# A change to a kernel

A Trainium2 kernel in raw Bass. Each change is traced through the code before it is run; then its result is given, and at the end why.

## The inputs

The reference program's inputs, by name, type and shape:

~~~text
L0_attn_x: float32 [8, 512, 128]
L0_attn_w_qkv: float32 [128, 3072]
L0_attn_w_out: float32 [1024, 128]
L0_attn_b_out: float32 [128]
L0_attn_ln_gamma: float32 [128]
L0_attn_ln_beta: float32 [128]
L0_ffn_gate_w: float32 [8, 128]
L0_ffn_w_up: float32 [8, 256, 128]
L0_ffn_w_down: float32 [8, 128, 256]
L0_ffn_expert_bias: float32 [8]
L1_attn_W_qkv: float32 [128, 3072]
L1_attn_b_qkv: float32 [3072]
L1_attn_W_out: float32 [1024, 128]
L1_attn_b_out: float32 [128]
L1_ffn_router_w: float32 [8, 128]
L1_ffn_wg: float32 [8, 128, 512]
L1_ffn_wu: float32 [8, 128, 512]
L1_ffn_wd: float32 [8, 512, 128]
~~~

## The kernel

This version passes the check below. Parts that the changes do not touch are left out, as marked.

~~~python
import numpy as np
import concourse.bass as bass
from concourse import mybir
from contextlib import ExitStack
P = 128
DIM = 128
BATCHES = 8
SEQ = 512
TILES_B = SEQ // P
TILES = BATCHES * TILES_B
INNER = 1024
GROUPS = INNER // P
N_GROUPS = BATCHES * GROUPS
EXPERTS = 8
TOP_K = 2
# ... lines 16 to 18 left out
CAP = int(1.25 * BATCHES * SEQ / EXPERTS)
SLOTS = EXPERTS * CAP
SLOT_TILES = CAP // P
SLOT_ROWS = SLOTS // P
# ... lines 23 to 30 left out
WHEN = (
    dict(project=(-0.11, 0.70), maxima=(0.98, 1.84), rows=(1.95, 1.95), probs=(2.25, 3.17), last=(3.25, 3.37),
         mix=(3.94, 4.55), out=(4.53, 5.01), ahead=(-2.31, -0.91), finish=(4.91, 4.91), settle=(5.57, 5.86)),
    dict(rows=(1.82, 1.82), queries=(0.75, 0.75), keys=(0.80, 0.80), values=(1.01, 1.01), maxima=(1.04, 1.48),
         probs=(3.03, 3.47), last=(3.43, 4.05), sums=(4.38, 4.38), mix=(4.38, 4.83), out=(4.93, 4.97),
         ahead=(-1.52, 0.45), route=(5.03, 10.53), ranks=(9.80, 10.86), keep=(10.00, 10.00)))
EXPERT_ROUNDS = 1.6
# ... lines 38 to 42 left out
C_IDENT = 0
C_BELOW = C_IDENT + P
# ... lines 45 to 47 left out
C_COUNT = C_SAME + P
C_ROW = C_COUNT + P
C_SHARE = C_ROW + 1
C_EMPTY = C_SHARE + 1
# ... lines 52 to 57 stand in the diff
    c[:, C_BELOW:C_LOWER] = (np.triu(np.ones((P, P)), 1) - 1) / P
    c[:, C_LOWER:C_SLOT0] = np.tril(np.ones((EXPERTS, EXPERTS)), -1).reshape(-1)
    c[:, C_SLOT0:C_SAME] = np.arange(EXPERTS) * SLOT_TILES + 1
    c[:, C_SAME:C_COUNT] = REACHED * np.tile(np.eye(EXPERTS), (PER_ROW, PER_ROW))
# ... lines 62 to 64 left out
    c[:, C_EMPTY:] = TILES * P + np.arange(P)[:, None] + P * (np.arange(SLOT_ROWS) % SLOT_TILES)
    return c
def program_order():
# ... lines 68 to 77 left out
        events.sort(key=lambda e: e[:2])
        order.extend((part, *at) for _, _, part, at in events)
        streams.clear()
    def experts0(s, at, routed):
# ... lines 82 to 84 left out
        for b in range(BATCHES):
            here = at + b * EXPERT_ROUNDS
            step = EXPERT_ROUNDS / (2 * EXPERTS)
            first = here - step if b == 0 else here
# ... lines 89 to 146 left out
class Ring:
# ... lines 148 to 163 left out
    def give(self, key):
        self.busy.remove(self.at[key])
# ... lines 166 to 172 left out
    def wait_ge(self, semaphore, value):
        if self.seen.get(semaphore.name, 0) < value:
            self.queue.wait_ge(semaphore, value)
            self.seen[semaphore.name] = value
class Plan:
# ... lines 178 to 187 left out
        self.fills, count = {}, dict.fromkeys(range(8), 0)
# ... lines 189 to 214 left out
    def route(self, s, b):
        return self.scored(("r", s, b))
    def ahead(self, l, b):
        yield from self.normalise(("a", l, b))
        yield
# ... lines 220 to 267 left out
    def sums(self, l, n):
# ... lines 269 to 290 left out
        for _ in range(8):
# ... lines 292 to 307 left out
    def experts1(self, s):
# ... lines 309 to 314 left out
        for key in (("place", s, 0), ("room", s), ("place", s, 1)):
# ... lines 316 to 339 left out
def build(nc, x, w_qkv0, w_out0, b_out0, gamma0, beta0, gate0, up0, down0, bias0,
# ... lines 341 to 344 left out
    u32 = mybir.dt.uint32
# ... lines 346 to 349 left out
    T_, S_, V_, G_, Y_ = nc.tensor, nc.scalar, nc.vector, nc.gpsimd, nc.sync
# ... lines 351 to 353 left out
    with ExitStack() as ctx:
        def sb(name, shape, dt=fp32):
            return ctx.enter_context(nc.sbuf_tensor(name, shape, dt))
        def sem(name):
            return ctx.enter_context(nc.semaphore(name))
        def sems(name, n):
            return [sem(f"{name}{i}") for i in range(n)]
        X = sb("X", [P, TILES, DIM])
        cst = sb("cst", [P, C_WIDTH])
        ident = cst[:, C_IDENT:C_BELOW]
# ... lines 364 to 367 left out
        count = cst[:, C_COUNT:C_ROW]
# ... lines 369 to 404 left out
        N_STACK = 3
        stack = [sb(f"stack{i}", [P, 2, 4, SEQ], f32r) for i in range(N_STACK)]
# ... lines 407 to 409 left out
        N_VALUES = 4
# ... lines 411 to 420 left out
        ARENA = 80 * 256
# ... lines 422 to 437 left out
        carve = Carve(ARENA - GROUPS * SEQ)
# ... lines 439 to 446 left out
        for at in (3 * TILE, IDLE * TILE):
            carve = Carve(at)
            hid0.append([carve(2, SEQ) for _ in range(3)])
        prob, total, inverse, weighted, mixed = [], [], [], [], []
        for l, heads in enumerate(HEADS):
            carve = Carve()
            prob.append([carve(heads, SEQ) for _ in range(N_PROB[l])])
            total.append([carve(heads, SEQ) for _ in range(2)])
            if l == 0:
                inverse.extend(carve(SEQ) for _ in range(2))
            weighted.append([carve(SEQ) for _ in range(2)])
            mixed.append(carve(GROUPS, SEQ))
        x_cols_low = [rounded(f"x_cols_low{i}", arena_at + 4 * (carve.at + i * SEQ), SEQ) for i in range(3)]
        qkv_high_at = ARENA - (TILES + TILES_B) * EXPERTS - 3 * INNER
        assert carve.at + 3 * SEQ <= qkv_high_at
        qkv_high = rounded("qkv_high", arena_at + 4 * qkv_high_at, 3 * INNER)
        COPIES = ((0, QH, KH), (32, QL, KH), (64, QH, KL))
# ... lines 464 to 469 stand in the diff
            return flat.rearrange(f"p ({names}) -> p {names}", **dict(zip("abcd", shape)))
        STEP = 16
        PAIRS = TOP_K * TILES // 2
        carve = Carve()
        w_by_expert = carve(EXPERTS, TILES)
        flags, upto = carve_bf16(2, EXPERTS, TILES), carve_bf16(2, EXPERTS, TILES)
        going_on = carve_bf16(EXPERTS, TILES)
        fits, placed, code = (carve(EXPERTS, TILES) for _ in range(3))
        weight_t = carve(TILES * EXPERTS)
        reach = carve(TILES * EXPERTS)
        cand, met, missed = (carve(1) for _ in range(3))
        cnt, share_bf16 = (carve_bf16(2)[:, 0:1] for _ in range(2))
        slot0_bf16, minus_tiles = carve_bf16(EXPERTS), carve_bf16(2)[:, 0:1]
        same_bf16, below_bf16, all_bf16 = (carve_bf16(P) for _ in range(3))
        thr_wide = carve(P)
        code_k, idx = carve(2, TILES), carve(2, TILES)
        within, slot_row = carve_bf16(2, TILES), carve_bf16(2, TILES)
        tile_number = carve_bf16(PAIRS, 2)
        numbers = carve_bf16(P, 2)
        here = carve.at
        row_hot = carve_bf16(2, PAIRS * SLOT_ROWS, 2)
        within_hot = [carve_bf16(STEP // 2, P, 2) for _ in range(2)]
# ... lines 492 to 498 stand in the diff
        rows_out = [carve(SLOT_TILES, DIM) for _ in range(2)]
        assert carve.at <= ARENA - GROUPS * SEQ
        carve = Carve(ARENA - GROUPS * SEQ)
        wg, wu, wd = (carve(2, HID1) for _ in range(3))
        assert carve.at <= KEEP
# ... lines 504 to 512 stand in the diff
        filled = sems("filled", 8)
        released = sems("released", 8)
        weighed = sem("weighed")
        step_done = sem("step_done")
        constants_set = sem("constants_set")
        var_ready = sem("var_ready")
        x_low, up_low = sem("x_low"), sem("up_low")
        ones_set = sem("ones_set")
        weights_low = sem("weights_low")
        slot_weights = sem("slot_weights")
        searching = sem("searching")
        flagged = sem("flagged")
        rows_hot = sem("rows_hot")
        hot = sem("hot")
        routed = sem("routed")
        hot_used = sem("hot_used")
        high = sem("high")
        x_high, up_high = sem("x_high"), sem("up_high")
        squared = sem("squared")
        max_high = sem("max_high")
        spread = sem("spread")
        logits_exp = sem("logits_exp")
        tables = sem("tables")
        row_parts = sem("row_parts")
        rows_high = sem("rows_high")
        weights_high = sem("weights_high")
        normed = sem("normed")
        y_normed = sem("y_normed")
        inverted = sem("inverted")
        rstd_ready = sem("rstd_ready")
        summed = sem("summed")
        qkv_rounded = sem("qkv_rounded")
        qkv_split = sem("qkv_split")
        x_rounded = sem("x_rounded")
        got_consts, got_small = sem("got_consts"), sem("got_small")
        got_x = sems("got_x", BATCHES)
        got_up, got_down, got_qkv = sem("got_up"), sem("got_down"), sem("got_qkv")
        stacked = sems("stacked", N_STACK)
        max_rows = sems("max_rows", N_STACK)
        tokens_stored = sems("tokens_stored", 2)
        gate_up_in, down_in = sems("gate_up_in", 2), sems("down_in", 2)
# ... lines 554 to 560 stand in the diff
            return released[bank[key]], nth[key] + 1
        def free(key):
            return (released[bank[key]], nth[key]) if nth[key] else None
        def all_stacked(n):
# ... lines 565 to 567 left out
        def all_max_rows(l, n):
            slot = n % N_STACK
            before_l = sum(32 for m in range(N_GROUPS) if m % N_STACK == slot) if l else 0
            return max_rows[slot], before_l + 32 * (1 + l) * (n // N_STACK + 1)
# ... lines 572 to 576 left out
        for key, slot in plan.xn.at.items():
            if key[0] == "r":
                stores[key] = 16 * (sum(plan.xn.at[k] == slot for k in stores) + 1)
        def tokens_sent(key):
            return tokens_stored[plan.xn.at[key]], stores[key]
        def all_tokens_sent(s):
            return [max((tokens_sent(k) for k in stores if k[1] <= s and plan.xn.at[k] == slot), key=lambda e: e[1])
# ... lines 584 to 591 stand in the diff
            return OUT_EPS if key[0] == "y" else LN_EPS
        def standardised(key):
            return (y_normed, key[1] + 1) if key[0] == "y" else (normed, plan.xn.number[key] + 1)
        def last_value(l, b):
            return written(("v", l, b * GROUPS + GROUPS - 1))
        def xt_free(key):
            if key[0] == "a":
                return [last_value(*key[1:])]
            if key[0] == "f":
                return [written(("logit", key)), (x_low, key[1] * BATCHES + key[2] + 1)]
            return [written(("logit", key))]
        def divided(l, n):
            return read(("dn" if l else "back", l, n))
        def last_of_slot(n_slots, slot):
# ... lines 606 to 608 left out
        def stack_free(l, n):
            slot = n % N_STACK
# ... lines 611 to 626 left out
        def _(queue):
# ... lines 628 to 646 left out
            def logits(key, weights):
                i = plan.xt.at[key]
                pe.wait_ge(*read(("norm", key)))
# ... lines 650 to 662 left out
            def route(s, b):
# ... lines 664 to 669 left out
            def ahead(l, b):
                yield
                yield
                turn_rows_of(("a", l, b))
                yield
            def compute0(s, b):
                def up(b, e):
                    halves_x = stack[X_STACK[s]][:, b % 2, 0:2, :]
                    for c in range(2):
                        col = (e * 2 + c) * P
                        pe.wait_ge(up_low, s * UP0 // SEQ + col // SEQ + 1)
                        pe.wait_ge(x_low, s * BATCHES + b + 1)
# ... lines 682 to 684 left out
                def down(e):
                    h = hid0[s][(b * EXPERTS + e) % 3]
                    pe.wait_ge(squared, ((s * BATCHES + b) * EXPERTS + e) * 2 + 2)
# ... lines 688 to 704 left out
            def project(l, n):
# ... lines 706 to 711 left out
                pe.wait_ge(*read(("norm", ("a", l, b))))
# ... lines 713 to 746 left out
            def maxima(l, n):
                if l == 0:
# ... lines 749 to 751 left out
                    for i in range(HEADS[l] * TILES_B):
                        h, qt = divmod(i, TILES_B)
                        bk, done = place(("score", l, n, i))
                        product(bk, st, 0, h, slice(qt * P, (qt + 1) * P), 96).then_inc(done, 1)
                        yield
                else:
                    hv = split[l][n % len(split[l])]
                    for w in "qk":
                        pe.wait_ge(*read((w, l, n)))
# ... lines 761 to 767 left out
            def rows_of_maxima(l, n):
                n_top = HEADS[l] * TILES_B
                pe.wait_ge(*read(("score", l, n, n_top - 1)))
                bk, done = place(("top", l, n))
                T_.matmul(bk[0:TOP_WIDTH, 0:P], top[n % 2][:, :], ident, is_transpose=True).then_inc(done, 1)
                yield
            def weigh(l, n, kt):
                width = WIDTH[l]
                pe.wait_ge(*read(("prob", l, n, kt, HEADS[l] - 1)))
                pe.wait_ge(*read(("v", l, n | l)))
# ... lines 778 to 822 left out
            def mix(l, n):
# ... lines 824 to 827 left out
                pe.wait_ge(*read(("dn", l, n)))
# ... lines 829 to 857 left out
            def search(s):
                pe.wait_ge(routed, (s + 1) * BATCHES)
                bk, done = place(("weights", s))
                per_row = P // EXPERTS
                turn(bk, [W[:, i * per_row:(i + 1) * per_row, :].rearrange("p t e -> p (t e)")
                          for i in range(TILES // per_row)]).then_inc(done, 1)
# ... lines 864 to 871 left out
                T_.matmul(bk[:, 0:P], thr_wide, ident, is_transpose=True).then_inc(done, 1)
# ... lines 873 to 907 left out
            def turn_gathered(s, e):
                i = e % 2
                pe.wait_ge(*experts_in(rows_ready, s, e, 16 * SLOT_TILES))
                for part, (lo, hi) in enumerate(((0, 4), (4, SLOT_TILES))):
                    bk, done = place(("rows", s, e, part))
                    turn(bk, [rows_in[i][:, t, 0:DIM] for t in range(lo, hi)]).then_inc(done, 1)
            def experts1(s):
# ... lines 915 to 917 left out
                for e in range(EXPERTS):
# ... lines 919 to 921 left out
                    pe.wait_ge(*read(("rows", s, e, 1)))
# ... lines 923 to 934 left out
                    pe.wait_ge(*read(("wide", s, e, HID1 // P - 1, 1)))
# ... lines 936 to 948 left out
        def _(queue):
# ... lines 950 to 993 left out
            def prepare0(s, b):
# ... lines 995 to 997 left out
                act.wait_ge(*read(("norm", key)))
# ... lines 999 to 1002 left out
                S_.activation(stack[X_STACK[s]][:, g, 0, :], xT[plan.xt.at[key]][:, :], ACT.Copy).then_inc(x_high, 1)
                yield
                act.wait_ge(*written(("logit", key)))
                if b >= 2:
                    act.wait_ge(*read(("down", s, b - 2, EXPERTS - 1)))
                elif s:
                    act.wait_ge(*read(("down", 0, BATCHES - 2 + b, EXPERTS - 1)))
# ... lines 1010 to 1013 left out
            def route(s, b):
# ... lines 1015 to 1018 left out
                act.wait_ge(*read(("logit", ("r", s, b))))
                S_.activation(r_score[:, :, :], r_value[:, :, :], ACT.Exp).then_inc(logits_exp, 1)
                yield
            def ahead(l, b):
                yield from normalise(("a", l, b), b)
                fill_xt(("a", l, b))
                yield
            def compute0(s, b):
                def up(b, e):
                    n = (s * BATCHES + b) * EXPERTS + e
                    h = hid0[s][(b * EXPERTS + e) % 3]
                    for c in range(2):
                        key = ("up", s, b, e, c)
                        part = h[:, c, :]
                        if c == 0:
                            if b * EXPERTS + e >= 3:
                                act.wait_ge(*written(("down", s, *divmod(b * EXPERTS + e - 3, EXPERTS))))
# ... lines 1036 to 1041 left out
                        act.wait_ge(*read(key))
# ... lines 1043 to 1051 left out
            def project(l, n):
                b, g = divmod(n, GROUPS)
                hv = split[l][n % len(split[l])]
                for which, (w, hi) in enumerate((("q", QH), ("k", KH))):
# ... lines 1056 to 1058 left out
                    elif l:
                        act.wait_ge(*read(("narrow", 0, EXPERTS - 1, 1)))
# ... lines 1061 to 1074 left out
                if l:
                    pair, first = (n - n % 2) % N_VALUES, n % 2 * 2
# ... lines 1077 to 1127 left out
            def mix(l, n):
# ... lines 1129 to 1139 left out
                act.wait_ge(*read(("turned", l, n)))
# ... lines 1141 to 1144 left out
            def experts1(s):
# ... lines 1146 to 1157 left out
                def split_weights(e):
# ... lines 1159 to 1163 left out
                        act.wait_ge(*region_free(s))
                    for j, w in enumerate((wg, wu)):
                        S_.activation(stack[i][:, 0, 2 * j, :], w[:, i, :], ACT.Copy).then_inc(weights_high, 1)
                def make_tables():
# ... lines 1168 to 1180 stand in the diff
                make_tables()
                split_weights(0)
                act.wait_ge(rows_hot, s + 1)
                S_.activation(row_hot[:, 0, :, :], slot_hot, ACT.Copy, scale=row_number).then_inc(row_parts, 1)
                turn_gathered(0)
                for e in range(EXPERTS):
                    i = e % 2
                    for f in range(HID1 // P):
                        for half in range(2):
                            at = (e * HID1 // P + f) * 2 + half
                            key = ("gate", s, e, f, half)
                            if at >= 3:
                                old = divmod(at - 3, 2 * HID1 // P)
                                act.wait_ge(*read(("wide", s, old[0], *divmod(old[1], 2))))
# ... lines 1195 to 1203 left out
                    if e >= 2:
                        act.wait_ge(*all_scattered(s, e - 2))
# ... lines 1206 to 1218 left out
        def _(queue):
            dve = Engine(queue)
            counts = {}
            def tick(ins, semaphore=step_done):
                ins.then_inc(semaphore, 1)
                counts[semaphore.name] = counts.get(semaphore.name, 0) + 1
                return semaphore, counts[semaphore.name]
            def give(ins, key):
                ins.then_inc(released[bank[key]], 1)
                return read(key)
            x_done = [(got_x[b], 16) for b in range(BATCHES)]
            latest = {}
            def moments(key, sources):
# ... lines 1232 to 1235 left out
                for t in range(TILES_B):
                    dve.wait_ge(*st[t])
                    ins = V_.bn_aggr(mv[i][:, t, :], stats[i][:, t, :])
# ... lines 1239 to 1245 stand in the diff
                yield
            def ranks(value, rank):
                wide = [P, TILES_B, EXPERTS, EXPERTS]
                vj = value.unsqueeze(2).to_broadcast(wide)
                ve = value.unsqueeze(3).to_broadcast(wide)
# ... lines 1251 to 1257 left out
                c = tick(V_.tensor_tensor(equal[:, :, :, :], equal[:, :, :, :], lower.to_broadcast(wide), ALU.mult))
# ... lines 1259 to 1275 left out
            def prepare0(s, b):
# ... lines 1277 to 1279 left out
                dve.wait_ge(x_high, s * BATCHES + b + 1)
# ... lines 1281 to 1286 left out
                dve.wait_ge(*read(("logit", key)))
# ... lines 1288 to 1299 left out
            def compute0(s, b):
                weight = gate_weight[b % 2]
                def up(b, e):
                    at = b * EXPERTS + e
                    key = ("up", s, b, e, 1)
                    if at >= 3:
                        dve.wait_ge(*written(("down", s, *divmod(at - 3, EXPERTS))))
# ... lines 1307 to 1312 left out
                def down(e):
# ... lines 1314 to 1316 left out
                    dve.wait_ge(*x_done[b])
                    for t in range(TILES_B):
                        tile = b * TILES_B + t
                        ins = V_.scalar_tensor_tensor(
# ... lines 1321 to 1376 left out
            def mix(l, n):
# ... lines 1378 to 1400 left out
                dve.wait_ge(*read(("o", l, n)))
# ... lines 1402 to 1409 left out
            def row(r):
                return rows[:, r, :].unsqueeze(1).to_broadcast([P, TILES_B, DIM])
            def project_out(l, b):
                key, xb = ("out", l, b), X[:, b * TILES_B:(b + 1) * TILES_B, :]
                rows_b = psum[:, bank[key], :].rearrange("p (t d) -> p t d", t=TILES_B)
                for _ in range(8):
                    yield
                dve.wait_ge(got_small, 16 * N_SMALL)
                if l:
                    dve.wait_ge(*read(("fold",)))
                    dve.wait_ge(*written(key))
                    a = tick(V_.tensor_tensor(rows_b, rows_b, row(3), ALU.add))
                    dve.wait_ge(*a)
                    dve.wait_ge(*x_done[b])
                    x_done[b] = give(V_.tensor_tensor(xb, xb, rows_b, ALU.add), key)
# ... lines 1425 to 1430 stand in the diff
            def finish(b):
                dve.wait_ge(*latest["y"])
                moments(("y", b), [y[:, t, :] for t in range(TILES_B)])
                yield
            def settle(b):
                key, xb = ("settle", b), X[:, b * TILES_B:(b + 1) * TILES_B, :]
# ... lines 1437 to 1439 left out
                a = tick(V_.tensor_tensor(rows_b, rows_b, row(1), ALU.mult))
                dve.wait_ge(*a)
                a = tick(V_.tensor_tensor(rows_b, rows_b, row(2), ALU.add))
                dve.wait_ge(*a)
                dve.wait_ge(*x_done[b])
                x_done[b] = give(V_.tensor_tensor(xb, xb, rows_b, ALU.add), key)
                yield
            def ahead(l, b):
                key = ("a", l, b)
                yield from normalise(key, b)
                if l:
                    i = plan.xt.at[key]
                    dve.wait_ge(x_rounded, b + 1)
                    give(V_.tensor_tensor(x_cols_low[i][:, :], psum[:, bank["norm", key], :],
                                          x_cols_high[i][:, :].bitcast(fp32), ALU.subtract), ("norm", key))
                yield
# ... lines 1456 to 1468 left out
            def route(s, b):
                key, here = ("r", s, b), slice(b * TILES_B, (b + 1) * TILES_B)
# ... lines 1471 to 1477 left out
                if "route" in latest:
                    dve.wait_ge(*latest["route"])
# ... lines 1480 to 1485 left out
                dve.wait_ge(logits_exp, s * BATCHES + b + 1)
# ... lines 1487 to 1495 left out
                if s == 0:
                    dve.wait_ge(*read(("out", 0, BATCHES - 1)))
# ... lines 1498 to 1512 left out
                latest["route"] = tick(V_.tensor_tensor(W[:, here, :], value, r_inv[:, :].unsqueeze(2).to_broadcast(wide),
                                                        ALU.mult), routed)
                yield
            def bits(v):
                return v.bitcast(i32)
# ... lines 1518 to 1539 left out
            def positions(s):
# ... lines 1541 to 1601 left out
                tick(V_.tensor_tensor(row_hot[:, 1].rearrange("p (j r) x -> p j r x", j=PAIRS),
                                      slot_hot.rearrange("p (j r) x -> p j r x", j=PAIRS),
                                      by_pair(tile_number, PAIRS, SLOT_ROWS), ALU.mult))
                half = STEP // 2
                for i in range(blocks):
                    if i >= 2:
                        dve.wait_ge(hot_used, s * (blocks - 1) + i - 1)
                    tick(V_.tensor_tensor(within_hot[i % 2], numbers.unsqueeze(1).to_broadcast([P, half, P, 2]),
                                          by_pair(within_of[:, i * half:(i + 1) * half], half, P), ALU.is_equal), hot)
                key = ("tokens", s)
                dve.wait_ge(*written(key))
                tile_of = psum[:, bank[key], SLOT_ROWS:2 * SLOT_ROWS]
                a = tick(V_.scalar_tensor_tensor(out=empty, in0=tile_of, scalar=0.5, in1=empty_row,
                                                 op0=ALU.is_lt, op1=ALU.mult))
# ... lines 1616 to 1624 stand in the diff
                    flat = halves[i].rearrange("p a b -> p (a b)")
                    dve.wait_ge(*experts_in(rows_ready, s, e, 16 * SLOT_TILES))
                    tick(V_.tensor_scalar(slot_weight[:, e, :], rows_in[i][:, :, DIM + e], 0.5, None, ALU.mult),
                         slot_weights)
                    for part, (lo, hi) in enumerate(((0, 4), (4, SLOT_TILES))):
                        key = ("rows", s, e, part)
                        dve.wait_ge(rows_high, (s * EXPERTS + e) * 2 + part + 1)
                        give(V_.tensor_tensor(flat[:, CAP + lo * P:CAP + hi * P], psum[:, bank[key], 0:(hi - lo) * P],
                                              flat[:, lo * P:hi * P].bitcast(fp32), ALU.subtract), key)
                def split_weights(e):
                    i = e % 2
                    for j, w in enumerate((wg, wu)):
                        dve.wait_ge(weights_high, (s * EXPERTS + e) * 2 + j + 1)
                        tick(V_.tensor_tensor(stack[i][:, 0, 2 * j + 1, :], w[:, i, :],
# ... lines 1639 to 1643 left out
                for e in range(EXPERTS):
                    if e >= 2:
                        dve.wait_ge(*written(("narrow", s, e - 2, 1)))
                    for f in range(HID1 // P):
                        for half in range(2):
                            at = (e * HID1 // P + f) * 2 + half
                            key = ("wide", s, e, f, half)
                            dve.wait_ge(*read(("gate", s, e, f, half)))
                            dve.wait_ge(*written(key))
                            give(V_.tensor_tensor(hid1[e % 2][:, f, half * HALF_CAP:(half + 1) * HALF_CAP],
                                                  psum[:, bank[key], 0:HALF_CAP], gated[at % 3], ALU.mult), key)
                            if f == 0 and half == 0 and e + 1 < EXPERTS:
                                split_weights(e + 1)
                    if e + 1 < EXPERTS:
                        turn_gathered(e + 1)
                yield
            tick(V_.memset(ones[:, :], 1.0), constants_set)
# ... lines 1661 to 1666 stand in the diff
        @block.gpsimd
        def _(queue):
            pool = Engine(queue)
            def invert_deviation(key):
# ... lines 1671 to 1673 left out
                G_.tensor_scalar(rstd[i][:, :], mv[i][:, :, 1], eps_of(key), None, ALU.add).then_inc(inverted, 1)
                pool.wait_ge(inverted, 3 * at + 1)
                G_.tensor_tensor(rstd[i][:, :], rstd[i][:, :], minus_half[:, :], ALU.pow).then_inc(inverted, 1)
                pool.wait_ge(inverted, 3 * at + 2)
                G_.tensor_tensor(shift[i][:, :], mv[i][:, :, 0], rstd[i][:, :], ALU.mult).then_inc(inverted, 1)
                pool.wait_ge(inverted, 3 * at + 3)
                G_.tensor_scalar(shift[i][:, :], shift[i][:, :], -1.0, None, ALU.mult).then_inc(rstd_ready, 1)
# ... lines 1681 to 1685 left out
            def probabilities(l, n):
                heads = HEADS[l]
                to = total[l][n % 2]
                for kt in range(TILES_B):
# ... lines 1690 to 1692 left out
                    if kt:
                        old = prob[l][(tile - 1) % N_PROB[l]] if kt == 1 else to
                        pool.wait_ge(*read(("prob", l, n, kt, heads - 1)))
# ... lines 1696 to 1701 left out
                        for h in range(heads):
                            ins = G_.tensor_tensor(to[:, h, :], old[:, h, :], prob[l][tile % N_PROB[l]][:, h, :], ALU.add)
# ... lines 1704 to 1710 left out
            def experts1(s):
                def gather_rows(e):
                    i = e % 2
# ... lines 1714 to 1720 stand in the diff
                        pool.wait_ge(slot_weights, s * EXPERTS + e - 1)
                    for t in range(SLOT_TILES):
                        r = e * SLOT_TILES + t
                        G_.indirect_dma_start(
                            rows_in[i][:, t, :], None, tokens,
# ... lines 1726 to 1741 stand in the diff
                    if e + 2 < EXPERTS:
                        gather_rows(e + 2)
                    scatter_rows(e)
                yield
            play(order, dict(prepare0=of_batch("f"), route=of_batch("r"), ahead=of_batch("a"), probs=probabilities,
                             finish=finish, experts1=experts1))
        @block.sync
        def _(queue):
            sp = Engine(queue)
            def load(to, of, semaphore):
                Y_.dma_start(to, of).then_inc(semaphore, 16)
            def load0(s):
                if s:
                    sp.wait_ge(*last_value(0, BATCHES - 1))
                load(weights0[s][0], up0, got_up)
                if s:
                    yield
                    yield
                    for slot in (IDLE, IDLE + 1):
                        for event in idle_tile(slot):
                            sp.wait_ge(*event)
                source = down0.rearrange("p (h e c) d -> h p e c d", h=2, c=2)
                for h in range(2):
                    load(down_w[s][h], source[h], got_down)
                yield
            def load_attention(l):
                if l:
                    sp.wait_ge(*written(("down", 1, BATCHES - 1, EXPERTS - 1)))
                    sp.wait_ge(*written(("out", 0, BATCHES - 1)))
                load(wqkv[:, :], (w_qkv0, w_qkv1)[l], got_qkv)
                load(wout[:, :, :], (w_out0, w_out1)[l], got_qkv)
                if l == 0:
                    sp.wait_ge(got_consts, 16)
# ... lines 1775 to 1781 stand in the diff
                    return
                hv, st, width = split[l][n % len(split[l])], stack[n % N_STACK], WIDTH[l]
                yield
                yield
                if stack_free(l, n):
                    sp.wait_ge(*stack_free(l, n))
                for w in "qk":
                    sp.wait_ge(*read((w, l, n)))
                for at, q_part, k_part in COPIES:
                    for h in range(HEADS[l]):
                        Y_.dma_start(
# ... lines 1793 to 1796 left out
            def rows_of_maxima(l, n):
                s, i, st = n % N_STACK, n % 2, stack[n % N_STACK]
                if l and stack_free(l, n):
                    sp.wait_ge(*stack_free(l, n))
                sp.wait_ge(*read(("top", l, n)))
                for r, part in enumerate((mh[i], ml[i])):
                    if l:
                        for h in range(HEADS[l]):
                            Y_.dma_start(
                                top_rows[s][64 * h + r:64 * h + r + 1, :].rearrange("a (t q) -> a t q", t=TILES_B).bitcast(fp32),
                                part[h * TILES_B:(h + 1) * TILES_B, :].bitcast(fp32)).then_inc(max_rows[s], 16)
                    else:
                        Y_.dma_start(st[96 + r:97 + r, 0, :, :].rearrange(
# ... lines 1810 to 1815 stand in the diff
                yield
                sp.wait_ge(normed, plan.xn.number[key] + 1)
                if s:
                    for j in range(2):
                        sp.wait_ge(*experts_in(rows_ready, 0, EXPERTS - 2 + j, 16 * SLOT_TILES))
                here = slice(b * TILES_B, (b + 1) * TILES_B)
                Y_.dma_start(tokens_v[:, here, 0:DIM], xn[i][:, :, :]).then_inc(tokens_stored[i], 16)
# ... lines 1823 to 1830 stand in the diff
            def experts1(s):
                def load_gate_up(e):
                    i = e % 2
                    load(wg[:, i, :], wg1[:, e, :], gate_up_in[i])
                    load(wu[:, i, :], wu1[:, e, :], gate_up_in[i])
                def load_down(e):
                    load(wd[:, e % 2, :, :], wd1[:, e, :, :], down_in[e % 2])
                sp.wait_ge(*written(("out", s, BATCHES - 1)))
# ... lines 1839 to 1841 left out
                for e in range(EXPERTS):
                    if e == 0:
                        sp.wait_ge(weights_low, s * EXPERTS * 2 + 2)
                        load_gate_up(2)
                    if 0 < e + 1 < EXPERTS and e + 3 < EXPERTS:
                        sp.wait_ge(weights_low, (s * EXPERTS + e + 1) * 2 + 2)
                        load_gate_up(e + 3)
                    if e + 2 < EXPERTS:
                        sp.wait_ge(*written(("narrow", s, e, 1)))
# ... lines 1851 to 1859 stand in the diff
            for r, v in enumerate((b_out0, gamma0, beta0, b_out1)):
                load(rows[:, r, :], v.partition_broadcast(P), got_small)
            load(gate_b[:, :], bias0.partition_broadcast(P), got_small)
            load(gate_w[:, :], gate0, got_small)
            load(router_w[:, :], router1, got_small)
            load(bqk[:, :], b_qk1, got_small)
            load(bv[:, :], b_v1, got_small)
# ... lines 1867 to 1873 stand in the diff
            sp.wait_ge(weights_stored, 32 * BATCHES)
def lay_out(inputs):
    f = {k: np.asarray(v) for k, v in inputs.items()}
    w1, b1 = f["L1_attn_W_qkv"], f["L1_attn_b_qkv"]
    a = {
        "x": f["L0_attn_x"],
        "w_qkv0": f["L0_attn_w_qkv"],
        "w_out0": f["L0_attn_w_out"].reshape(GROUPS, P, DIM).transpose(1, 0, 2),
        "b_out0": f["L0_attn_b_out"], "gamma0": f["L0_attn_ln_gamma"], "beta0": f["L0_attn_ln_beta"],
        "gate0": f["L0_ffn_gate_w"].T,
        "up0": f["L0_ffn_w_up"].transpose(2, 0, 1).reshape(DIM, EXPERTS * HID0),
        "down0": f["L0_ffn_w_down"].transpose(2, 0, 1).reshape(2, P, EXPERTS, DIM)
                  .transpose(1, 2, 0, 3).reshape(P, EXPERTS * 2, DIM),
# ... lines 1887 to 1899 left out
def kernel(**inputs):
# ... lines 1901 to 1904 left out
    for name, a in lay_out(inputs).items():
        arrays[f"in_{name}"] = a
        args[name] = nc.dram_tensor(f"in_{name}", a.shape, mybir.dt.from_np(a.dtype),
                                    kind="ExternalInput").ap()
# ... lines 1909 to 1911 left out
~~~

## The check

Each version is built for the chip and then run in the instruction-level simulator with its race detector on. The run must end, and the outputs must be finite and agree with the reference within bounds. A version can fail by a data race, a semaphore race, a deadlock, NaN or inf, wrong values, a read of memory that it has not written, or a refusal by the build. The simulator fills memory that was never written with NaN and refuses most reads of bytes that still belong to an earlier tile. The race detector takes semaphore waits and drains, with what follows from them, as order. Queue order serves between TensorE's matmuls and transposes, except in the row-tile case below; on another engine it does not order a compute instruction's write after an earlier compute instruction's read, whatever the distance. It also counts as data races, when nothing orders them, two engines on one PSUM bank and 32-partition quadrant, reads included; two matmuls from different row tiles of one tiling mode into one bank and quadrant; and two Pool instructions in which different Q7 cores both read or both write the same 16 partitions, the cores being counted from each operand's start partition. A wait on an engine's compute instruction covers its earlier compute instructions. Most reads of SBUF or PSUM bytes last written under another tensor's name are refused, padding included.

## Change 1, to the kernel above

~~~diff
--- before.py
+++ after.py
@@ -52,6 +52,7 @@
 C_WIDTH = C_EMPTY + SLOT_ROWS
 PER_ROW = P // EXPERTS
 REACHED = 4.0
+SECOND_CHOICE = P // 2
 def constants():
     c = np.zeros((P, C_WIDTH), np.float32)
     c[:, C_IDENT:C_BELOW] = np.eye(P)
@@ -464,6 +465,7 @@
         KEEP = ARENA - (TILES + TILES_B) * EXPERTS
         carve = Carve(KEEP)
         W, rank = carve(TILES, EXPERTS), carve(TILES_B, EXPERTS)
+        made_rows = [stack[2][:, 1, 2 * i:2 * i + 2, :].bitcast(fp32).rearrange("p k (t d) -> p k t d", d=DIM) for i in range(2)]
         def carve_bf16(*shape):
             flat = carve(int(np.prod(shape)) // 2).bitcast(bf16)
             names = " ".join("abcd"[:len(shape)])
@@ -492,7 +494,7 @@
         slot_hot = carve_bf16(PAIRS * SLOT_ROWS, 2)
         carve = Carve(here)
         hid1 = [carve(HID1 // P, CAP) for _ in range(2)]
-        token_of, empty = carve(SLOT_ROWS), carve(SLOT_ROWS)
+        token_of, row_of, empty = (carve(SLOT_ROWS) for _ in range(3))
         rows_in = [carve(SLOT_TILES, DIM + EXPERTS) for _ in range(2)]
         slot_weight = carve(EXPERTS, SLOT_TILES)
         gated = [carve(HALF_CAP) for _ in range(3)]
@@ -504,9 +506,9 @@
         wd = wd.rearrange("p e (f d) -> p e f d", d=DIM)
         psum = ctx.enter_context(nc.psum_tensor("psum", [P, 8, 512], fp32))
         tokens = nc.dram_tensor("tokens", ((SLOT_TILES + TILES) * P, DIM + EXPERTS), fp32, kind="Internal").ap()
-        sums = nc.dram_tensor("sums", ((SLOT_TILES + TILES) * P, DIM), fp32, kind="Internal").ap()
+        made = nc.dram_tensor("made", ((SECOND_CHOICE + TILES) * P, DIM), fp32, kind="Internal").ap()
         tokens_v = tokens.rearrange("(t p) d -> p t d", p=P)
-        sums_v = sums.rearrange("(t p) d -> p t d", p=P)
+        made_v = made.rearrange("(t p) d -> p t d", p=P)
         out_rows = out.rearrange("b s d -> (b s) d")
         out_v = out_rows.rearrange("(t p) d -> p t d", p=P)
         x_v = x.rearrange("b (t p) d -> b p t d", p=P)
@@ -554,7 +556,11 @@
         rows_ready = sems("rows_ready", 2)
         no_token, weights_stored, sums_stored = sem("no_token"), sem("weights_stored"), sem("sums_stored")
         scattered = sem("scattered")
+        zeros_set = sem("zeros_set")
+        got_made = sems("got_made", 2)
+        made_added = sem("made_added")
         N_SMALL, TABLES = 9, 9
+        ROWS_WITHOUT = 16 * (2 * SLOT_TILES + TOP_K * BATCHES)
         def written(key):
             return filled[bank[key]], fills[key]
         def read(key):
@@ -584,8 +590,6 @@
                     for slot in range(2) if any(plan.xn.at[k] == slot and k[1] <= s for k in stores)]
         def all_scattered(s, e):
             return scattered, 16 * SLOT_TILES * (s * EXPERTS + e + 1)
-        def x_settled(s, b):
-            return read(("out", 1, b)) if s else read(("down", 1, b, EXPERTS - 1))
         def experts_in(sems_, s, e, each):
             return sems_[e % 2], each * (s * EXPERTS // 2 + e // 2 + 1)
         def eps_of(key):
@@ -1168,13 +1172,12 @@
                     act.wait_ge(*region_free(s))
                     act.wait_ge(got_consts, 16)
                     act.wait_ge(constants_set, 1)
-                    each_tile = [P, 2, TILES]
                     for to, of, scale in ((same_bf16, same_expert, 1.0), (share_bf16, share, 1.0),
                                           (below_bf16, below, 1.0), (all_bf16, ones[:, :], 1.0 / P),
                                           (slot0_bf16, slot0, 1.0), (minus_tiles, ones[:, 0:1], -float(SLOT_TILES)),
                                           (numbers, count.unsqueeze(2).to_broadcast([P, P, 2]), 1.0),
                                           (tile_number.rearrange("p (k t) x -> p k (t x)", k=2),
-                                           count[:, 1:1 + TILES].unsqueeze(1).to_broadcast(each_tile), 1.0)):
+                                           count.rearrange("p (k t) -> p k t", k=TOP_K)[:, :, 1:1 + TILES], 1.0)):
                         S_.activation(to, of, ACT.Copy, scale=scale).then_inc(tables, 1)
                     act.wait_ge(routed, (s + 1) * BATCHES)
                     S_.activation(w_by_expert, W.rearrange("p t e -> p e t"), ACT.Copy).then_inc(tables, 1)
@@ -1239,7 +1242,12 @@
                     tick(ins, var_ready if t == TILES_B - 1 else step_done)
             def normalise(key, b):
                 if key[:2] == ("a", 1):
-                    x_done[b] = got_x[b], 32
+                    xb = X[:, b * TILES_B:(b + 1) * TILES_B, :]
+                    dve.wait_ge(got_made[b % 2], 32 * (b // 2 + 1))
+                    for choice in range(TOP_K):
+                        dve.wait_ge(*x_done[b])
+                        x_done[b] = tick(V_.tensor_tensor(xb, xb, made_rows[b % 2][:, choice], ALU.add),
+                                         made_added if choice == TOP_K - 1 else step_done)
                 dve.wait_ge(*x_done[b])
                 moments(key, [X[:, b * TILES_B + t, :] for t in range(TILES_B)])
                 yield
@@ -1425,6 +1433,8 @@
                 else:
                     if b:
                         dve.wait_ge(y_normed, b)
+                    else:
+                        dve.wait_ge(no_token, ROWS_WITHOUT)
                     dve.wait_ge(*written(key))
                     latest["y"] = give(V_.tensor_tensor(y[:, :, :], rows_b, row(0), ALU.add), key)
                 yield
@@ -1616,9 +1626,11 @@
                 dve.wait_ge(*a)
                 a = tick(V_.tensor_tensor(token_of, psum[:, bank[key], 0:SLOT_ROWS], empty, ALU.add))
                 dve.wait_ge(*a)
-                give(V_.scalar_tensor_tensor(
-                    out=bits(token_of), in0=tile_of, scalar=float(P), in1=token_of,
-                    op0=ALU.mult, op1=ALU.add), key)
+                a = tick(V_.scalar_tensor_tensor(
+                    out=bits(row_of), in0=tile_of, scalar=float(P), in1=token_of,
+                    op0=ALU.mult, op1=ALU.add))
+                dve.wait_ge(*a)
+                give(V_.tensor_scalar(bits(token_of), bits(row_of), SECOND_CHOICE * P - 1, None, ALU.bitwise_and), key)
             def experts1(s):
                 def turn_gathered(e):
                     i = e % 2
@@ -1661,6 +1673,7 @@
             tick(V_.memset(minus_half[:, :], -0.5), constants_set)
             for t in top:
                 tick(V_.memset(t[:, :], 0.0), constants_set)
+            tick(V_.memset(y[:, :, :], 0.0), zeros_set)
             play(order, dict(load0=load0, prepare0=prepare0, compute0=compute0, project=project, maxima=maxima,
                              rows=rows_of_maxima, mix=mix, out=project_out, finish=finish, settle=settle, route=route,
                              ahead=ahead, fold=fold, split_qkv=split_qkv, experts1=experts1))
@@ -1714,7 +1727,7 @@
                     pool.wait_ge(*read(("tokens", s)))
                     for event in all_tokens_sent(s):
                         pool.wait_ge(*event)
-                    pool.wait_ge(no_token, 48 * SLOT_TILES)
+                    pool.wait_ge(no_token, ROWS_WITHOUT)
                     pool.wait_ge(weights_stored, 16 * BATCHES * (s + 1))
                     if e >= 2:
                         pool.wait_ge(*written(("rows", s, e - 2, 1)))
@@ -1726,16 +1739,23 @@
                             bass.IndirectOffsetOnAxis(ap=token_of[:, r:r + 1].bitcast(u32), axis=0),
                             bounds_check=(SLOT_TILES + TILES) * P - 1, oob_is_err=False).then_inc(rows_ready[i], 16)
                 def scatter_rows(e):
-                    pool.wait_ge(sums_stored, 16 * BATCHES * (s + 1))
-                    if s or e:
-                        pool.wait_ge(*(all_scattered(s, e - 1) if e else all_scattered(0, EXPERTS - 1)))
+                    if s:
+                        pool.wait_ge(sums_stored, 16 * BATCHES)
+                        if e:
+                            pool.wait_ge(*all_scattered(s, e - 1))
                     for t in range(SLOT_TILES):
                         r = e * SLOT_TILES + t
                         pool.wait_ge(*read(("narrow", s, e, t // 4)))
-                        G_.indirect_dma_start(
-                            (sums, out_rows)[s], bass.IndirectOffsetOnAxis(ap=token_of[:, r:r + 1].bitcast(u32), axis=0),
-                            rows_out[e % 2][:, t, :], None, bounds_check=(TILES if s else SLOT_TILES + TILES) * P - 1,
-                            oob_is_err=s == 0, compute_op=ALU.add).then_inc(scattered, 16)
+                        if s:
+                            G_.indirect_dma_start(
+                                out_rows, bass.IndirectOffsetOnAxis(ap=token_of[:, r:r + 1].bitcast(u32), axis=0),
+                                rows_out[e % 2][:, t, :], None, bounds_check=TILES * P - 1, oob_is_err=False,
+                                compute_op=ALU.add).then_inc(scattered, 16)
+                        else:
+                            G_.indirect_dma_start(
+                                made, bass.IndirectOffsetOnAxis(ap=row_of[:, r:r + 1].bitcast(u32), axis=0),
+                                rows_out[e % 2][:, t, :], None, bounds_check=(SECOND_CHOICE + TILES) * P - 1,
+                                oob_is_err=True).then_inc(scattered, 16)
                 gather_rows(0)
                 gather_rows(1)
                 for e in range(EXPERTS):
@@ -1775,7 +1795,11 @@
                     for t in range(SLOT_TILES):
                         load(tokens_v[:, TILES + t, 0:DIM], ident, no_token)
                         load(tokens_v[:, TILES + t, DIM:], cst[:, C_SLOT0:C_SAME], no_token)
-                        load(sums_v[:, TILES + t, :], ident, no_token)
+                    sp.wait_ge(zeros_set, 1)
+                    for choice in range(TOP_K):
+                        for b in range(BATCHES):
+                            first = choice * SECOND_CHOICE + b * TILES_B
+                            load(made_v[:, first:first + TILES_B, :], y[:, :, :], no_token)
                 yield
             def project(l, n):
                 if l:
@@ -1810,6 +1834,15 @@
                             "a h (t q) -> a (h t) q", t=TILES_B).bitcast(fp32),
                             part[0:HEADS[l] * TILES_B, :].bitcast(fp32)).then_inc(max_rows[s], 16)
                 yield
+            def load_made(b):
+                for choice in range(TOP_K):
+                    first = choice * SECOND_CHOICE + b * TILES_B
+                    load(made_rows[b % 2][:, choice], made_v[:, first:first + TILES_B, :], got_made[b % 2])
+            def ahead(l, b):
+                if l and 0 < b < BATCHES - 1:
+                    sp.wait_ge(made_added, b)
+                    load_made(b + 1)
+                yield
             def route(s, b):
                 key = ("r", s, b)
                 i = plan.xn.at[key]
@@ -1823,8 +1856,9 @@
                 yield
             def keep(s, b):
                 here = slice(b * TILES_B, (b + 1) * TILES_B)
-                sp.wait_ge(*x_settled(s, b))
-                Y_.dma_start((sums_v, out_v)[s][:, here, :], X[:, here, :]).then_inc(sums_stored, 16)
+                if s:
+                    sp.wait_ge(*read(("out", 1, b)))
+                    Y_.dma_start(out_v[:, here, :], X[:, here, :]).then_inc(sums_stored, 16)
                 sp.wait_ge(routed, s * BATCHES + b + 1)
                 Y_.dma_start(tokens_v[:, here, DIM:], W[:, here, :]).then_inc(weights_stored, 16)
                 yield
@@ -1851,9 +1885,8 @@
                         load_down(e + 2)
                 if s == 0:
                     sp.wait_ge(*all_scattered(s, EXPERTS - 1))
-                    for b in range(BATCHES):
-                        here = slice(b * TILES_B, (b + 1) * TILES_B)
-                        load(X[:, here, :], sums_v[:, here, :], got_x[b])
+                    for b in range(2):
+                        load_made(b)
                 yield
             load(cst[:, :], consts, got_consts)
             load(X[:, 0:TILES_B, :], x_v[0], got_x[0])
@@ -1867,7 +1900,7 @@
             for b in range(1, BATCHES):
                 load(X[:, b * TILES_B:(b + 1) * TILES_B, :], x_v[b], got_x[b])
             play(order, dict(load0=load0, load_attention=load_attention, project=project, rows=rows_of_maxima,
-                             route=route, keep=keep, experts1=experts1))
+                             ahead=ahead, route=route, keep=keep, experts1=experts1))
             sp.wait_ge(*all_scattered(1, EXPERTS - 1))
             for event in all_tokens_sent(1):
                 sp.wait_ge(*event)
~~~

### Trace

1. The hunks, in order.
 - `SECOND_CHOICE = P // 2` = 64 tiles.
 - `made_rows[i]` views `stack[2][:, 1, 2i:2i+2, :]` as [P, 2, 4, 128].
 - `row_of` is carved between `token_of` and `empty`, 40 words.
 - DRAM `sums` is replaced by `made`, (64+32)*128 = 12288 rows.
 - New semaphores are `zeros_set`, `got_made` (2) and `made_added`; `ROWS_WITHOUT` = 16*(10+16) = 416. `x_settled` is gone.
 - `tile_number` is filled from `count` split in two.
 - DVE `normalise(("a",1,b))` adds two made rows to `X`.
 - `project_out` batch 0 waits on `no_token`.
 - `row_of`, then `token_of = row_of & 8191`.
 - `y` is memset to 0. The gather's `no_token` target becomes 416.
 - `scatter_rows` is plain into `made` for s = 0, without the old waits; it adds into `out_rows` for s = 1.
 - SP stores zeros to `made`, gains `load_made` and `ahead`, trims `keep` to s = 1 for `X`, and loads made batches 0 and 1 after the experts.

2. Space. With HID1 = 512 (`w[:, i, :]` goes into a SEQ-wide slice), `here` = 2858 words. Then hid1 takes 5120, the three vectors 120, rows_in 1360, slot_weight 40, gated 960 and rows_out 1280, ending at 11738. The limit is 20480-4096 = 16384, so it fits. `row_of` lies at 8018..8058, over old `slot_hot` (7466..8746). DVE writes it after `dve.wait_ge(*written(("tokens", s)))`, and that product used both `row_hot` halves, which were made from `slot_hot`. The old `empty` held the same bytes under the same condition.

3. Are the row numbers right? `count` is 128 wide, so k = 2 gives t = 64, and `[:, :, 1:33]` picks positions 1..32 and 65..96; the contents of `count` are in left-out lines, its use as 1-based tile numbers fits 0..127. The destination view of [32, 2] is [2, 32], so the shapes agree. Values to 96 are exact in bf16. A second choice has row 8192 more, at most 12287, equal to the bounds check. `& 8191` gives the token row back; empty rows 4096..4735 stay below 8192 and survive. The operands of the AND are int32 in SBUF with an int immediate. The Trainium skill on scalar operands says that in bit-vector mode an immediate is a raw 32-bit pattern, so the mask is meaningful. `dve.wait_ge(*a)` stands between the write and read of `row_of`.

4. Zero rows. `y` is set, `zeros_set` goes to 1, SP waits on it and sends 16 loads of [P, 4, 128], plus 10 for `tokens`: 26*16 = 416. The first DVE write to `y` afterwards, at b = 0, waits `no_token` 416, which closes write-after-read. Every gather waits 416 before any scatter. Both choices' rows 0..4095 and 8192..12287 are written before a load reads them, including tokens dropped by capacity.

5. The layer-1 load protocol. Batches 0 and 1 load after `all_scattered(0, 7)`, 32 on each `got_made`. At SP `ahead(1, 1)`, `made_added` >= 1 means batch 0 was added, then batch 2 goes into slot 0; DVE waits 64 there. At b = 6, `made_added` >= 6 means batch 5 is done, and batch 7 loads into slot 1, waited as 32*4 = 128. Each slot has one batch in flight. The two adds wait on `x_done[b]` in between, and `moments` waits on `made_added`. Nothing waits on a later event.

6. Is `stack[2][:, 1]` free in layer 1? SP `project` returns at once for l = 1, so the copies are not made. `top_rows`, `split` and `x_cols_high` are defined in left-out lines, so their overlap cannot be settled. The experts show only `stack[i]`, i = e % 2, in printed lines.

7. `keep` and `sums_stored`: for s = 1 there are 8 stores, 128 in all, and the wait is `16 * BATCHES` = 128. It agrees. Within s = 1, scatter e waits for e-1 still.

8. The removed wait in `scatter_rows`. For s = 0 the pool now waits only on `read(("narrow", 0, e, t // 4))`. Formerly scatter e also waited on `all_scattered(s, e - 1)`. Who counts on that order? All 40 DMAs of s = 0 raise the single semaphore `scattered` by 16. ACT has `if e >= 2: act.wait_ge(*all_scattered(s, e - 2))`, placed before the reuse of `rows_out[e % 2]`.

9. Run it at e = 2. ACT waits `scattered` >= 16*5*1 = 80, meant to be the five DMAs of expert 0. Has expert 1's scatter been issued by then? Pool's needs are `narrow` (0,1,0) and (0,1,1), drained before or beside ACT's work on expert 2. Between scatter 0 and scatter 1 pool issues only `gather_rows(3)`, whose waits are on `tokens`, `tokens_stored`, `no_token`, `weights_stored`, `slot_weights` and `written(("rows", 0, 1, 1))`. None waits for scatter 0. So up to ten DMAs can be raising `scattered`, and 80 can come from, say, four of expert 0 and one of expert 1.

10. Does issue order on the Pool queue close this? The Trainium skill on DMA says completion is not ordered between DMAs, and that with two in flight on one semaphore the later one's engine completions can fill the count. It does not close. The printed code elsewhere keeps one semaphore per parity (`rows_ready`, `gate_up_in`, `got_made`), but `scattered` has one.

11. A middle trip, e = 5: the target is 320 for experts 0..3, while expert 4's DMAs may be in flight. Expert 3 was not ordered before 4, so it is the same. At the end SP waits 640, the full total, which is sound. In s = 1 each expert is ordered by the kept wait. The fault is in s = 0, e = 2 to 7, and as a consequence `rows_out[0]` could be overwritten while expert 0's scatter still reads it.

12. A second effect of the removal: empty slots of neighbouring experts write the same `made` rows, 4096 + p + 128*(r % 5), with no order between them. Capacity is 640 while 8192 choices over 8 experts average 1024, so empty slots are unlikely; this race depends on data.

13. Weighing. Steps 2 to 5 and 7 close, and step 6 stays open in unseen lines. Step 9 is independent of data: a wait on `scattered` can be met by increments of a different expert. It comes first at ACT's wait for 80 in experts1(0), e = 2. The same missing order could be named as a data race on `rows_out`, but the ambiguous wait is its cause. The forecast is a semaphore race.

Verdict before the run: it fails with a semaphore race (chance of passing: 10 in 100).

### Result

The version failed with a semaphore race.

~~~text
SemaphoreRace: Activation (I-24034) waits for semaphore $180 scattered >= 480, which can be met by Pool (I-36884) (incremented it to 416), Pool (I-36887) (incremented it to 432), Pool (I-36890) (incremented it to 448), Pool (I-36893) (incremented it to 464), Pool (I-36897) (incremented it to 480) and also by Pool (I-36901) (incremented it to 496), Pool (I-36904) (incremented it to 512), Pool (I-36907) (incremented it to 528), Pool (I-36910) (incremented it to 544), Pool (I-36914) (incremented it to 560): on hardware the wait may pass after either.
~~~

## Trying a fix

Step 9 of the trace found this fault. ACT's wait at e = 7 asks `scattered` >= 480 (experts 0 to 5); the first five increments, 416 to 480, are expert 5's, and 496 to 560 are expert 6's. The s = 0 scatter must again wait for its predecessor. That also orders step 12's shared rows, which one semaphore per parity would not.

~~~diff
--- before.py
+++ after.py
@@ -1742,6 +1742,6 @@
                     if s:
                         pool.wait_ge(sums_stored, 16 * BATCHES)
-                        if e:
-                            pool.wait_ge(*all_scattered(s, e - 1))
+                    if e:
+                        pool.wait_ge(*all_scattered(s, e - 1))
                     for t in range(SLOT_TILES):
                         r = e * SLOT_TILES + t
~~~

Expert e's five increments are now issued only after the count 80 * e is full, so no wait on `scattered` can be met by a later expert. The wait stood in the passing kernel at the same place, so no new cycle is likely. Plain stores into `made` remain. The risk is a fault hidden behind this one, chiefly `made_rows` overlapping something in left-out lines. Chance of passing: 82 in 100.

The patched version passed the check.

The run confirms that the restored wait cures the fault; the patched version was not run on a chip. It adds more order than the count needs: for s = 0 each scatter from e = 1 on waits for its predecessor, so the overlap of successive experts' stores is given up, while the plain stores into `made` stay.

## Why change 1 failed

The rule is in the Trainium skill on DMA: two DMAs in flight on one semaphore can fill each other's count, so an intermediate target does not say whose data has landed. An increment that a wait did not count is safe when it is ordered after that wait or after the increments that it counted. The removed `all_scattered(s, e - 1)` gave the second order. On a chip ACT could overwrite `rows_out` while a scatter still reads it (not run).

The trace in hindsight. The forecast was right, by the real cause. Steps 8 to 10 decided it.

Step 13 does not match the message in "It comes first at ACT's wait for 80": the reported wait is the one at e = 7. Why no earlier wait was reported is not shown, so the run does not bear out step 9's case at e = 2 or step 11's range from e = 2; the message shows the fault at e = 7 alone.

The space total 11738, row limit 12287, 416, 128, 320 and 640 recount correctly. Step 6 rested on left-out lines; the patched version keeps that layout and passed. The restored wait also orders step 12's writes to empty rows between experts, so that run does not show whether they would have raced without it.

To carry over. When a change removes a wait that serialised groups of DMAs, recheck each intermediate target on their shared semaphore: with two groups in flight it no longer says which group landed.
